# A change to a kernel

A Trainium2 kernel in raw Bass. Each change is traced through the code before it is run; then its result is given, and at the end why.

## The inputs

The reference program's inputs, by name, type and shape:

~~~text
x: float32 [16, 128, 256]
ctx_1024: float32 [16, 128, 256]
L0_attn_Wk: float32 [256, 256]
L0_attn_Wv: float32 [256, 256]
L0_attn_Wo: float32 [256, 256]
L0_attn_freqs: float32 [256]
L0_ffn_router_w: float32 [8, 256]
L0_ffn_up_proj: float32 [8, 256, 512]
L0_ffn_down_proj: float32 [8, 256, 256]
~~~

## The kernel

This version passes the check below. Parts that the changes do not touch are left out, as marked.

~~~python
from contextlib import ExitStack
import numpy as np
import concourse.bass as bass
from concourse import mybir
ALU = mybir.AluOpType
ACT = mybir.ActivationFunctionType
AX_X = mybir.AxisListType.X
F32 = mybir.dt.float32
F32R = mybir.dt.float32r
F16 = mybir.dt.float16
I32 = mybir.dt.int32
P = 128
B, T, D = 16, 128, 256
KC = D // P
PAIRS = B // 2
E, DH = 8, 256
TOPK = 2
N = B * T
TILES = (N * TOPK + E * (P - 1)) // P
# ... lines 20 to 23 left out
ROUND = 12582912.0
TWO_PI = 2.0 * np.pi
TURN_HI = 6.28125
TURN_MID = float(np.float32(np.round((TWO_PI - TURN_HI) * 2.0 ** 21) / 2.0 ** 21))
TURN_LO = float(np.float32(TWO_PI - TURN_HI - TURN_MID))
SIN_MAX = 3.1415925
EB, LB = 10, 6
# ... lines 31 to 39 stand in the diff
C_NEG = C_CODE + TOPK * B
C_END = C_NEG + TOPK * B
H_STRICT, H_ONES, H_ROW = 0, P, 2 * P
H_END = 3 * P
W_UP, W_DOWN = 0, KC * 2 * DH
W_END = W_DOWN + KC * D
# ... lines 46 to 52 stand in the diff
def shape_constants():
    i = np.arange(P)
# ... lines 55 to 72 left out
def decoder_block(nc, x, xT, ctxt, ctxT, wvT, woT, freq, routerT, weights, consts, halves, out):
    with ExitStack() as scope:
        def sb(name, shape, dt=F32):
            return scope.enter_context(nc.sbuf_tensor(name, shape, dt))
# ... lines 77 to 80 left out
        const = sb("const", [P, C_END])
# ... lines 82 to 86 left out
        angle = sb("angle", [P, 2, D])
        turns = sb("turns", [P, 2, D])
# ... lines 89 to 101 stand in the diff
            return space[:, taken[0] - words:taken[0]].bitcast(dt)
        work = space[:, 0:8 * 2 * D].rearrange("p (a b n) -> p a b n", a=4, b=2)
# ... lines 104 to 107 left out
        back = sb("back", [P, 2, 2, D])
# ... lines 109 to 136 left out
        st3 = sb("st3", [P, PAIRS, 2, 6])
        mv3 = sb("mv3", [P, PAIRS, 2, 2])
        sd3 = sb("sd3", [P, PAIRS, 2])
        rs3 = sb("rs3", [P, PAIRS, 2])
        shift3 = sb("shift3", [P, PAIRS, 2])
        shift1, shift2 = sb("shift1", [P, 2]), sb("shift2", [P, 2])
        eps3 = sb("eps3", [P, 1])
        half = sb("half", [P, H_END], F16)
# ... lines 145 to 152 left out
        pick = sb("pick", [P, TOPK * B, E])
# ... lines 154 to 161 left out
        need = sb("need", [P, E])
        upto = [sb(f"upto{n}", [P, 2 * E]) for n in range(4)]
        placed = sb("placed", [P, TOPK * B, E])
        rank = sb("rank", [P, TOPK * B])
        tile_in = sb("tile_in", [P, TOPK * B])
        tile_from = sb("tile_from", [P, TOPK * B])
        part = sb("part", [P, TOPK * B])
        tile_no = sb("tile_no", [P, TOPK * B])
        row_no = sb("row_no", [P, TOPK * B])
        beyond = sb("beyond", [P, NE])
# ... lines 172 to 181 stand in the diff
        tile_is_l = part_of_space(TOPK * B * LT // 2, F16).rearrange("p (n r) -> p n r", r=LT)
        code = sb("code", [P, TILES])
        coded = sb("coded", [P, TILES])
# ... lines 185 to 191 stand in the diff
        expert_idx = sb("expert_idx", [P, TILES], I32)
        xs_hi, xs_lo, hid_hi, hid_lo = ([parts[:, RING * n + s, :, :] for s in range(RING)] for n in range(4))
# ... lines 194 to 200 left out
        p_c = ps("p_c", [P, 2, 2, D])
        p_y = ps("p_y", [P, 2, D])
        p_t = ps("p_t", [P, 2, KC, T])
        p_s = ps("p_s", [P, 2 * D])
        p_a = ps("p_a", [P, 2, D])
# ... lines 206 to 209 left out
        r2_7 = [p_c[:, 1, 0, :], p_v[:, 0, :]]
        plog_7 = p_c[:, 0, 0, 0:2 * E].rearrange("p (q e) -> p q e", q=2)
        scores = p_s[:, 0:2 * T].rearrange("p (q s) -> p q s", q=2)
        rowsum = p_r[:, 0:2]
        plog = p_r[:, 64:64 + 2 * E].rearrange("p (q e) -> p q e", q=2)
# ... lines 215 to 223 stand in the diff
        p_down = [p_s[:, 0:D], p_a[:, 0, :], p_r[:, 0:D]]
        rs3_again = p_a[:, 1, 0:2 * PAIRS].rearrange("p (j q) -> p j q", q=2)
        tri = const[:, C_TRI:C_TRI + P]
        ident = const[:, C_IDENT:C_IDENT + P]
        decay = const[:, C_DECAY:C_DECAY + P].rearrange("p (a s) -> p a s", a=1).to_broadcast([P, 2, T])
# ... lines 229 to 233 left out
        gate_ok, row_no_ok, row_hot2_ok = sem("gate_ok"), sem("row_no_ok"), sem("row_hot2_ok")
        off_ok, row_hot3_ok, tile_is_ok = sem("off_ok"), sem("row_hot3_ok"), sem("tile_is_ok")
        second_ok, first_row_ok, rank_ok = sem("second_ok"), sem("first_row_ok"), sem("rank_ok")
        route, shift_ok, exp_ok, chosen_ok, place_ok = (sem(n) for n in (
            "route", "shift_ok", "exp_ok", "chosen_ok", "place_ok"))
        row_hot_ok, tile_hot_ok, inv_ok, index_ok, x2_saved = (sem(n) for n in (
            "row_hot_ok", "tile_hot_ok", "inv_ok", "index_ok", "x2_saved"))
        xs_ok = [sem(f"xs_ok{s}") for s in range(HELD)]
# ... lines 242 to 246 left out
        put_ok = [sem(f"put_ok{s}") for s in range(HELD)]
        y_back = [sem(f"y_back{j}") for j in range(PAIRS)]
        gates_saved, gate_at_ok = sem("gates_saved"), sem("gate_at_ok")
        r3_ok, st3_ok, mv3_ok, sd3_ok, rs3_ok, shift3_ok, res_ok, res2_ok = (sem(n) for n in (
            "r3_ok", "st3_ok", "mv3_ok", "sd3_ok", "rs3_ok", "shift3_ok", "res_ok", "res2_ok"))
        out_ok = sem("out_ok")
# ... lines 253 to 260 left out
        clear_ok = sem("clear_ok")
# ... lines 262 to 275 left out
        def pipeline(engine, step, first=-1):
# ... lines 277 to 291 left out
        def _(sp):
            def flat(v):
# ... lines 294 to 328 left out
            sp.dma_start(const[:], consts).then_inc(const_in, 16)
# ... lines 330 to 332 left out
            sp.dma_start(half[:], halves).then_inc(half_in, 16)
# ... lines 334 to 336 left out
            for q in range(2):
                sp.dma_start(gate_rows[:, EB // 2:, q, :], freqs[:, 0:TOPK * LB // 2].rearrange("p (j c) -> p j c", c=TOPK)).then_inc(
# ... lines 339 to 347 left out
            def store_gates(first, end):
                for q in range(2):
                    sp.dma_start(gate_rows[:, first // 2:end // 2, q, :],
                                 gate_pair[:].rearrange("p (j q) c -> p j q c", q=2)[:, first // 2:end // 2, q, :]).then_inc(
                                     gates_saved, 16)
            sp.wait_ge(gate_ok, 2)
            store_gates(0, EB)
            for s in range(2):
                sp.wait_ge(x2_out[s], 64)
            sp.sem_inc(x2_saved, 1)
# ... lines 358 to 371 stand in the diff
                    sp.wait_ge(res2_ok, j - BY_DVE + 1)
                    sp.dma_start(out[j][:, D:], res[:, j, 1, :]).then_inc(out_ok, 16)
            sp.wait_ge(out_ok, 16 * (2 * PAIRS - BY_DVE))
        @block.tensor
        def _(pe):
# ... lines 377 to 389 left out
            def step(i, s, has):
# ... lines 391 to 412 left out
                if has(1):
                    first = not has(0)
# ... lines 415 to 554 left out
            def above(place, b, new):
                return nc.tensor.matmul(place, half[:, H_ONES:H_ONES + P],
                                        chosen[:, b:b + 1, :].to_broadcast([P, place.shape[1], E]),
                                        start=new, stop=True, skip_group_check=True)
# ... lines 559 to 590 left out
            for c in range(TOPK):
                names = range(c * EB, (c + 1) * EB)
                for n in names:
                    if n in ACT_EARLY:
                        pe.wait_ge(row_hot3_ok, ACT_EARLY.index(n) + 1)
                    elif n in POOL_EARLY:
                        pe.wait_ge(row_hot2_ok, POOL_EARLY.index(n) + 1)
                    else:
                        pe.wait_ge(row_hot_ok, DVE_EARLY.index(n) + 1)
                    if n == 0:
                        pe.wait_ge(logits_ok, 8)
                    last = nc.tensor.matmul(inv_e[c], row_hot[:, n, :], tile_is_e[:, n, :],
                                            start=(n == names[0]), stop=(n == names[-1]))
            last.then_inc(inv_ok, 1)
# ... lines 605 to 612 stand in the diff
            def split_product(dst, lhs_hi, lhs_lo, col, width, start):
                n = 0
# ... lines 615 to 627 left out
            def tile(k, at, has):
# ... lines 629 to 642 left out
                if has(0):
# ... lines 644 to 647 left out
                    if k == 2:
                        pe.wait_ge(rank_ok, 2)
# ... lines 650 to 657 left out
                if has(-2):
# ... lines 659 to 662 left out
                    if k == 2:
                        pe.wait_ge(rank_ok, 2)
                    if k == LATE_INVERSE:
                        pe.wait_ge(tile_is_ok, 3)
                        for c in range(TOPK):
                            names = [*range(c * EB, (c + 1) * EB), *range(NE + c * LB, NE + (c + 1) * LB)]
# ... lines 669 to 676 stand in the diff
                        pe.wait_ge(gather_ok, 2)
                    split_product(p_down[s], hid_hi[s], hid_lo[s], W_DOWN, D, down_at).then_inc(down_ok, 1)
            tile_pipeline(tile)
        @block.vector
# ... lines 681 to 686 stand in the diff
            count = [0]
# ... lines 688 to 700 left out
            def arguments(h):
# ... lines 702 to 706 left out
                nc.vector.tensor_scalar(angle[:, h, :], t, SIN_MAX, -SIN_MAX, ALU.min, ALU.max).then_inc(sine_ok, 1)
# ... lines 708 to 714 left out
            def statistics(j, src, st, mv, r_ok, st_ok, mv_ok):
                dve.wait_ge(r_ok, j + 1)
                for q in range(2):
                    nc.vector.bn_stats(st[:, q, :], src[:, q, :]).then_inc(st_ok, 1)
                dve.wait_ge(st_ok, 2 * j + 2)
                dve.sem_inc(carried, 1)
                for q in range(2):
                    nc.vector.bn_aggr(mv[:, q, :], st[:, q, :]).then_inc(mv_ok, 1)
# ... lines 723 to 742 left out
            def note(name, ins):
                links[0] += 1
                noted[name] = links[0]
                ins.then_inc(route, 1)
            def after_op(name):
                dve.wait_ge(route, noted[name])
            def select(g, c, part):
                first, end = (0, EB) if g == 0 else (EB, B)
# ... lines 751 to 777 left out
            def gates(first, end, part):
                b = slice(first, end)
                if part == 0:
                    dve.wait_ge(exp_ok, 1 if first == 0 else 2)
                    note("tsum", nc.vector.tensor_tensor(tsum[:, b], expd[:, 0, b], expd[:, 1, b], ALU.add))
                elif part == 1:
                    note("gdiff", nc.vector.tensor_tensor(gdiff[:, b], expd[:, 1, b], expd[:, 0, b], ALU.subtract))
                elif part == 2:
                    after_op("tsum")
                    note("tinv", nc.vector.reciprocal(tinv[:, b], tsum[:, b]))
                elif part == 3:
                    after_op("gdiff")
                    after_op("tinv")
                    nc.vector.scalar_tensor_tensor(gate_pair[:, b, 1], gdiff[:, b], 2.0, tinv[:, b], ALU.mult, ALU.mult).then_inc(gate_ok, 1)
                else:
                    after_op("tinv")
                    nc.vector.scalar_tensor_tensor(gate_pair[:, b, 0], expd[:, 0, b], 2.0, tinv[:, b], ALU.mult, ALU.mult).then_inc(gate_ok, 1)
            def make_row(n):
                nc.vector.tensor_scalar(row_hot[:, n, :], half[:, H_ROW:H_ROW + P], row_no[:, n:n + 1],
                                        const[:, C_CODE + n:C_CODE + n + 1], ALU.is_equal, ALU.mult).then_inc(row_hot_ok, 1)
            def running(n):
                by = 2 ** n
                after_op("upto")
                note("upto", nc.vector.tensor_tensor(upto[n + 1][:, E:], upto[n][:, E:], upto[n][:, E - by:2 * E - by], ALU.add))
# ... lines 802 to 845 left out
            def offset(shift, mv, rs, shift_ok):
# ... lines 847 to 885 left out
            nc.vector.reciprocal(vinv[:], vmax[:]).then_inc(vinv_ok, 1)
# ... lines 887 to 889 left out
            nc.vector.reciprocal(rs2[:], sd2[:]).then_inc(rs2_ok, 1)
# ... lines 891 to 903 left out
            nc.vector.reciprocal(vinv[:], vmax[:]).then_inc(vinv_ok, 1)
# ... lines 905 to 908 left out
            dve.wait_ge(c_ok[1], 64)
# ... lines 910 to 916 stand in the diff
            root(sd2, rs2, sd2_ok, rs2_ok, 6)
            offset(shift2, mv2, rs2, shift2_ok)
            shift_by_top(0, EB)
# ... lines 920 to 930 left out
            note("tile_in", nc.vector.tensor_scalar(tile_in[:, 0:NE], part[:, 0:NE], ROUND, -ROUND, ALU.add, ALU.add))
            after_op("tile_in")
            nc.vector.scalar_tensor_tensor(row_no[:, 0:NE], tile_in[:, 0:NE], -float(P), rank[:, 0:NE],
                                           ALU.mult, ALU.add).then_inc(row_no_ok, 1)
# ... lines 935 to 937 left out
            nc.vector.tensor_scalar(need[:], place_e[:, EB, :], -HALF, 1.0 / P, ALU.add, ALU.mult).then_inc(rank_ok, 1)
            dve.wait_ge(rank_ok, 1)
            note("upto", nc.vector.tensor_scalar(upto[0][:, E:], need[:], ROUND, -ROUND, ALU.add, ALU.add))
            running(0)
            dve.wait_ge(row_no_ok, 1)
# ... lines 943 to 961 left out
            note("tile_from", nc.vector.tensor_tensor(tile_from[:, 0:NE], ends[:, 0, :], tile_in[:, 0:NE], ALU.add))
            after_op("tile_from")
            note("beyond", nc.vector.tensor_tensor(beyond[:], tile_from[:, 0:NE], ends[:, 1, :], ALU.is_ge))
            after_op("beyond")
            note("tile_no", nc.vector.scalar_tensor_tensor(tile_no[:, 0:NE], beyond[:], HIDE, tile_from[:, 0:NE], ALU.mult, ALU.add))
            after_op("tile_no")
# ... lines 968 to 971 left out
            note("past", nc.vector.tensor_tensor(past[:, 0:ET, :], const[:, C_ROW:C_ROW + ET].unsqueeze(2).to_broadcast([P, ET, E]),
                                                 caps[:, 1:2, :].to_broadcast([P, ET, E]), ALU.is_ge))
            select(1, 0, 0)
            after_op("past")
            note("expert", nc.vector.tensor_reduce(expert[:, 0:ET], past[:, 0:ET, :], AX_X, ALU.add))
            select(1, 0, 1)
            after_op("expert")
            nc.vector.tensor_scalar(expert_idx[:, 0:ET], expert[:, 0:ET], float(E - 1), float(W_END), ALU.min, ALU.mult).then_inc(
                index_ok, 1)
            select(1, 0, 2)
            def numbers(inv, tiles):
                note("code", nc.vector.tensor_copy(code[:, tiles], inv[0]))
                after_op("code")
                nc.vector.tensor_tensor(gather_idx[:, tiles], inv[1], code[:, tiles], ALU.add).then_inc(gather_ok, 1)
            def targets(inv, tiles, part_no):
                if part_no == 0:
                    note("coded", nc.vector.tensor_tensor(coded[:, tiles], inv[1], code[:, tiles], ALU.add))
                    nc.vector.tensor_scalar(second[:, tiles], inv[1], 0.0, None, ALU.is_gt).then_inc(second_ok, 1)
                elif part_no == 1:
                    after_op("coded")
                    dve.wait_ge(second_ok, 1 if tiles.start == 0 else 2)
# ... lines 993 to 1006 left out
            shift_by_top(EB, B)
# ... lines 1008 to 1010 left out
                targets(inv_e, early, part_no)
# ... lines 1012 to 1089 stand in the diff
                    dve.wait_ge(xhi_ok, k + 2)
                    nc.vector.tensor_tensor(xs_lo[s], p_xt, xs_hi[s].bitcast(F32), ALU.subtract).then_inc(xlo_ok, 1)
# ... lines 1092 to 1098 left out
                if has(-1):
                    s, _ = at(-1)
                    dve.wait_ge(hhi_ok, k)
                    nc.vector.tensor_tensor(hid_lo[s], p_ht, hid_hi[s].bitcast(F32), ALU.subtract).then_inc(hlo_ok, 1)
                if has(-2):
                    row = xs[(k - 2) % HELD][:, 0:D]
                    dve.wait_ge(down_ok, k - 1)
                    dve.wait_ge(gate_at_ok, k - 1)
                    nc.vector.scalar_tensor_tensor(row, p_down[at(-2)[0]], gate_at[:, k - 2:k - 1], row,
# ... lines 1108 to 1133 stand in the diff
            act.wait_ge(eps_ok, 2)
            nc.scalar.activation(unused[:], eps[:], ACT.Sin)
            act.wait_ge(wv_in, 16)
            nc.scalar.activation(wv_hi, wv[:], ACT.Copy).then_inc(wvhi_ok, 1)
            for h in range(2):
# ... lines 1139 to 1142 left out
                nc.scalar.activation(rotor[:, h, 1, :], angle[:, h, :], ACT.Sin).then_inc(rotor_ok, 1)
                act.wait_ge(cosine_ok, h + 1)
                nc.scalar.activation(rotor[:, h, 0, :], rem[:, h, :], ACT.Sin).then_inc(rotor_ok, 1)
            def step(i, s, has):
                if has(-1):
                    act.wait_ge(mv1_ok, 2 * i)
                    nc.scalar.activation(sd1[:], mv1[:, :, 1], ACT.Sqrt, bias=eps[:]).then_inc(sd1_ok, 1)
                    act.wait_ge(t1_ok, i)
                    nc.scalar.activation(x1T[:], p_t[:], ACT.Copy).then_inc(x1T_ok, 1)
                if has(-2):
                    act.wait_ge(mv2_ok, 2 * i - 2)
                    nc.scalar.activation(sd2[:], mv2[:, :, 1], ACT.Sqrt, bias=eps[:]).then_inc(sd2_ok, 1)
                if has(-1):
                    act.wait_ge(sum_ok, i)
                    nc.scalar.activation(vabs[:], rowsum, ACT.Abs).then_inc(vabs_ok, 1)
# ... lines 1158 to 1184 left out
            nc.scalar.activation(vabs[:], rowsum, ACT.Abs).then_inc(vabs_ok, 1)
            act.wait_ge(mv2_ok, 12)
            nc.scalar.activation(sd2[:], mv2[:, :, 1], ACT.Sqrt, bias=eps[:]).then_inc(sd2_ok, 1)
# ... lines 1188 to 1195 left out
            nc.scalar.activation(vabs[:], rowsum, ACT.Abs).then_inc(vabs_ok, 1)
# ... lines 1197 to 1201 left out
            nc.scalar.activation(cs[:, 0, :], c_in[1][:, 0, :], ACT.Copy, scale=vinv[:, 0:1]).then_inc(cs_ok, 1)
            act.wait_ge(mv2_ok, 14)
            nc.scalar.activation(sd2[:], mv2[:, :, 1], ACT.Sqrt, bias=eps[:]).then_inc(sd2_ok, 1)
# ... lines 1205 to 1211 left out
            nc.scalar.activation(sd1[:], mv1[:, :, 1], ACT.Sqrt, bias=eps[:]).then_inc(sd1_ok, 1)
# ... lines 1213 to 1216 left out
            normalised(1, x2[1], r2_7[1], rs1, shift1).then_inc(x2b_ok, 1)
            nc.scalar.activation(unused[:], eps[:], ACT.Exp)
# ... lines 1219 to 1229 stand in the diff
                    distance(ACT_EARLY[place + 1], place + 1)
                make_row(ACT_EARLY[place], place)
            act.wait_ge(half_in, 16)
            act.wait_ge(row_no_ok, 1)
            distance(ACT_EARLY[0], 0)
            early_row(0)
            act.wait_ge(shift_ok, 1)
            nc.scalar.activation(expd[:, :, 0:EB], shifted[:, :, 0:EB], ACT.Exp).then_inc(exp_ok, 1)
# ... lines 1238 to 1245 left out
            nc.scalar.activation(expd[:, :, EB:], shifted[:, :, EB:], ACT.Exp).then_inc(exp_ok, 1)
            nc.scalar.activation(unused[:], eps[:], ACT.Silu)
            def tile(k, at, has):
                if has(1):
# ... lines 1250 to 1252 left out
                    gates = xs[(k + 1) % HELD][:, D:ROW]
                    if k == -1 or k + 1 == ET:
                        act.wait_ge(second_ok, 1 if k == -1 else 2)
                    nc.scalar.activation(gate_at[:, k + 1:k + 2], second[:, k + 1:k + 2], ACT.Identity,
                                         scale=gates[:, 1:2], bias=gates[:, 0:1]).then_inc(gate_at_ok, 1)
# ... lines 1258 to 1270 left out
                if 0 <= k < len(ACT_LATE):
                    if k == 0:
                        act.wait_ge(row_no_ok, 2)
                    distance(ACT_LATE[k], len(ACT_EARLY) + k)
# ... lines 1275 to 1289 stand in the diff
            pool.wait_ge(wvhi_ok, 1)
            pool.wait_ge(cosine_ok, 1)
            nc.gpsimd.tensor_tensor(wv_lo, wv[:], wv_hi.bitcast(F32), ALU.subtract).then_inc(wvlo_ok, 1)
            def step(i, s, has):
                if has(0):
# ... lines 1295 to 1297 left out
                    nc.gpsimd.tensor_tensor(got, back[:, :, 0, :].rearrange("p q (k t) -> p q k t", k=KC),
                                            back[:, :, 1, :].rearrange("p q (k t) -> p q k t", k=KC), ALU.add).then_inc(got_ok, 1)
# ... lines 1300 to 1307 left out
                if has(2):
                    pool.wait_ge(xThi_ok, i + 2)
                    nc.gpsimd.tensor_tensor(xT_lo, xT_in[s], xT_hi.bitcast(F32), ALU.subtract).then_inc(xTlo_ok, 1)
                if has(0):
                    pool.wait_ge(hi_ok, i + 1)
                    nc.gpsimd.tensor_tensor(w_lo[:, bass.ds(i, 1), :].rearrange("p a n -> p (a n)"), w_in[s],
                                            w_hi[:, bass.ds(i, 1), :].rearrange("p a n -> p (a n)").bitcast(F32),
                                            ALU.subtract).then_inc(lo_ok, 1)
            pipeline(pool, step)
            for q in range(2):
# ... lines 1318 to 1320 left out
                nc.gpsimd.tensor_tensor(got[:, q, :, :], back[:, q, 0, :].rearrange("p (k t) -> p k t", k=KC),
                                        back[:, q, 1, :].rearrange("p (k t) -> p k t", k=KC), ALU.add).then_inc(
                                            first_got_ok if q == 0 else got_ok, 1)
            pool.wait_ge(hi_ok, 8)
            nc.gpsimd.tensor_tensor(w_lo[:, PAIRS - 1, :], w_in[1], w_hi[:, PAIRS - 1, :].bitcast(F32),
                                    ALU.subtract).then_inc(lo_ok, 1)
# ... lines 1327 to 1329 left out
            for q in range(2):
                last = nc.gpsimd.tensor_tensor(cs[:, q, :], c_in[0][:, q, :], vinv[:, q:q + 1].to_broadcast([P, D]), ALU.mult)
# ... lines 1332 to 1340 stand in the diff
                nc.gpsimd.indirect_dma_start(xs[k % HELD], None, x2_dram,
                                             bass.IndirectOffsetOnAxis(ap=gather_idx[:, k:k + 1], axis=0)).then_inc(
                                                 xs_ok[k % HELD], 16)
            pool.wait_ge(x2_saved, 1)
# ... lines 1345 to 1355 stand in the diff
                if k + 3 >= ET and has(3):
                    gather(k + 3)
                if k == 2 or k == ET + 2:
                    pool.wait_ge(scatter_ok, 1 if k == 2 else 2)
                if has(-2):
                    s = (k - 2) % HELD
                    pool.wait_ge(ys_ok, k - 1)
# ... lines 1363 to 1372 stand in the diff
    from concourse import mybir as _mybir
    from concourse.bass_utils import run_bass_kernel_spmd as _run
    a = {k: _np.asarray(v) for k, v in inputs.items()}
    def rows(v):
        return v.reshape(PAIRS, 2, T, D).transpose(0, 2, 1, 3).reshape(PAIRS, P, 2 * D)
# ... lines 1378 to 1381 left out
    consts, halves = shape_constants()
# ... lines 1383 to 1404 left out
~~~

## The check

Each version is built for the chip and then run in the instruction-level simulator with its race detector on. The run must end, and the outputs must be finite and agree with the reference within bounds. A version can fail by a data race, a semaphore race, a deadlock, NaN or inf, wrong values, a read of memory that it has not written, or a refusal by the build. The simulator fills memory that was never written with NaN and refuses most reads of bytes that still belong to an earlier tile.

## Change 1, to the kernel above

~~~diff
--- before.py
+++ after.py
@@ -31,9 +31,12 @@
 NE, NL = TOPK * EB, TOPK * LB
 ET = -(-(EB * T * TOPK - E * (P - 1)) // P)
 LT = TILES - ET
-LATE_INVERSE = 8
+LATE_INVERSE = 9
+GROUPS = 3
+FIRST_DONE, NEXT_DONE = ((b * T * TOPK + E * (P - 1)) // P for b in (EB, B - 2))
+LEAD = 16
 ACT_EARLY, POOL_EARLY, DVE_EARLY = (0, 1, 2, 3, 10, 11, 12, 13), (4, 5, 6, 7, 14, 15, 16), (8, 9, 17, 18, 19)
-ACT_LATE, DVE_LATE = (20, 21, 22, 23, 24, 26, 27, 28), (25, 29, 30, 31)
+ACT_LATE, POOL_LATE = (20, 21, 22, 23, 24, 26, 27, 28, 29), (25, 30, 31)
 C_DECAY, C_TRI, C_IDENT, C_ONE, C_ROW = 0, P, 2 * P, 3 * P, 3 * P + 1
 C_PREF = C_ROW + P
 C_CODE = C_PREF + E
@@ -46,7 +49,8 @@
 LATE = 6
 RING = 3
 ROW = D + TOPK
-HELD = 8
+HELD = 13
+AHEAD = 9
 BY_DVE = 6
 HALF = 63.5
 HIDE = 64.0
@@ -89,13 +93,13 @@
         rem = sb("rem", [P, 2, D])
         rotor = sb("rotor", [P, 2, 2, D])
         keep = sb("keep", [P, PAIRS * 2 * D])
-        res = keep[:].rearrange("p (j q d) -> p j q d", q=2, d=D)
         xs = [keep[:, s * ROW:(s + 1) * ROW] for s in range(HELD)]
         w_in = [keep[:, s * W_END:(s + 1) * W_END] for s in range(2)]
         x_in = [keep[:, 2 * W_END + s * 2 * D:2 * W_END + (s + 1) * 2 * D].rearrange("p (q d) -> p q d", q=2)
                 for s in range(2)]
         space = sb("space", [P, PAIRS * TOPK * 2 * D])
         y_all = space[:].rearrange("p (j q c d) -> p j q c d", j=PAIRS, q=2, c=TOPK)
+        res = y_all[:, :, :, 0, :]
         taken = [8 * 2 * D]
         def part_of_space(words, dt=F32):
             taken[0] += words
@@ -172,10 +176,21 @@
         later = sb("later", [P, TOPK * B])
         caps = sb("caps", [P, 2, E])
         full = sb("full", [P, E])
-        offset_e = sb("offset_e", [P, E])
+        need_l = sb("need_l", [P, 2, E])
+        before_ceil = sb("before_ceil", [P, E])
+        looks = sb("looks", [P, 5, E])
+        offsets = sb("offsets", [P, 2, E])
+        run = [sb(f"run{n}", [P, LEAD + GROUPS * E]) for n in range(6)]
+        wanted = turns[:].rearrange("p h d -> p (h d)")[:, 0:5 * NL * E].rearrange("p (w n e) -> p w n e", w=5, e=E)
+        found = sb("found", [P, 5, NL])
+        passed = sb("passed", [P, 2, NL])
+        moved = sb("moved", [P, 2, NL])
+        partial = [sb(f"partial{n}", [P, NL]) for n in range(2)]
+        flat = sb("flat", [P, LT])
+        wraps = [sb(f"wraps{n}", [P, LT]) for n in range(3)]
         bounds = turns[:].rearrange("p h d -> p (h d)")[:, 0:2 * NE * E].rearrange("p (w n e) -> p w n e", w=2, e=E)
         ends = sb("ends", [P, 2, NE])
-        off = back[:].rearrange("p q h d -> p (q h d)").bitcast(F16)[:, 0:(len(ACT_EARLY) + len(ACT_LATE)) * P].rearrange(
+        off = back[:].rearrange("p q h d -> p (q h d)").bitcast(F16)[:, 0:2 * len(ACT_EARLY) * P].rearrange(
             "p (n r) -> p n r", r=P)
         row_hot = part_of_space(TOPK * B * P // 2, F16).rearrange("p (n r) -> p n r", r=P)
         tile_is_e = part_of_space(NE * ET // 2, F16).rearrange("p (n r) -> p n r", r=ET)
@@ -185,7 +200,8 @@
         twice = sb("twice", [P, TILES])
         second = sb("second", [P, TILES])
         padding = sb("padding", [P, TILES])
-        past = angle[:].rearrange("p h d -> p (h d)")[:, 0:TILES * E].rearrange("p (t e) -> p t e", e=E)
+        past_l = angle[:].rearrange("p h d -> p (h d)").bitcast(F16)[:, 0:LT * GROUPS * E].rearrange("p (t e) -> p t e", e=GROUPS * E)
+        past = angle[:].rearrange("p h d -> p (h d)")[:, 0:ET * E].rearrange("p (t e) -> p t e", e=E)
         expert = sb("expert", [P, TILES])
         gather_idx = sb("gather_idx", [P, TILES], I32)
         scatter_idx = sb("scatter_idx", [P, TILES], I32)
@@ -215,9 +231,9 @@
         p_idle = {"c": p_c[:, 0, 0, P:2 * P], "t": p_t[:, 0, 0, :]}
         step_angle, step_turns = [back[:, 0, 0, :], p_a[:, 0, :]], [turns[:, 0, :], p_a[:, 1, :]]
         place_e = p_s[:, 0:(EB + 1) * E].rearrange("p (b e) -> p b e", e=E)
-        place_l = p_c[:, 1, 0, 0:(LB + 1) * E].rearrange("p (b e) -> p b e", e=E)
+        place_l = p_c[:, 1, 0, 0:(LB + 2) * E].rearrange("p (b e) -> p b e", e=E)
         inv_e = [p_a[:, 0, 0:ET], p_r[:, 0:ET]]
-        inv_l = [p_s[:, D:D + LT], p_s[:, D + LT:D + 2 * LT]]
+        inv_l = [p_a[:, 1, 0:LT], p_a[:, 1, LT:2 * LT]]
         p_up = [p_v[:], p_c[:, 0, :, :], p_c[:, 1, :, :]]
         p_xt = p_y[:].rearrange("p q d -> p (q d)")[:, 0:D].rearrange("p (k t) -> p k t", k=KC)
         p_ht = p_t[:, 0, :, :]
@@ -358,14 +374,23 @@
             sp.wait_ge(gate_ok, 4)
             sp.wait_ge(first_row_ok, 48)
             store_gates(EB, B)
-            for s in range(HELD):
-                sp.wait_ge(put_ok[s], 16 * len(range(s, TILES, HELD)))
-            for j in range(PAIRS):
+            def wait_for_tiles(tiles):
+                for s in range(HELD):
+                    sp.wait_ge(put_ok[s], 16 * len(range(s, tiles, HELD)))
+            def load_pair(j):
                 sp.dma_start(y_all[:, j, :, :, :].rearrange("p q c d -> p (q c d)"), y_pairs[j]).then_inc(y_back[j], 16)
+            for j in range(EB // 2):
+                wait_for_tiles(FIRST_DONE + j)
+                load_pair(j)
+            for j in range(EB // 2, PAIRS - 1):
+                wait_for_tiles(NEXT_DONE)
+                load_pair(j)
+            wait_for_tiles(TILES)
+            load_pair(PAIRS - 1)
             for j in range(PAIRS):
                 if j < BY_DVE:
                     sp.wait_ge(res_ok, 2 * j + 2)
-                    sp.dma_start(out[j], res[:, j, :, :].rearrange("p q d -> p (q d)")).then_inc(out_ok, 16)
+                    sp.dma_start(out[j].rearrange("p (q d) -> p q d", q=2), res[:, j, :, :]).then_inc(out_ok, 16)
                 else:
                     sp.wait_ge(res_ok, BY_DVE + j + 1)
                     sp.dma_start(out[j][:, 0:D], res[:, j, 0, :]).then_inc(out_ok, 16)
@@ -605,8 +630,11 @@
             keep_busy(8, ident, "t")
             pe.wait_ge(chosen_ok, 2)
             before(place_l[:, 0:LB, :], EB, B, False)
-            for b in range(EB, B):
-                last = above(place_l[:, b - EB + 1:, :], b, False)
+            for b in range(EB, B - 2):
+                above(place_l[:, b - EB + 1:, :], b, False)
+            above(place_l[:, LB - 1:LB, :], B - 2, False)
+            for b in range(B - 2, B):
+                last = above(place_l[:, LB + 1:, :], b, False)
             last.then_inc(place_ok, 1)
             keep_busy(4, ident, "t")
             pe.wait_ge(index_ok, 1)
@@ -669,8 +697,8 @@
                             for n in names:
                                 if n in ACT_LATE:
                                     pe.wait_ge(row_hot3_ok, len(ACT_EARLY) + ACT_LATE.index(n) + 1)
-                                elif n in DVE_LATE:
-                                    pe.wait_ge(row_hot_ok, len(DVE_EARLY) + DVE_LATE.index(n) + 1)
+                                elif n in POOL_LATE:
+                                    pe.wait_ge(row_hot2_ok, len(POOL_EARLY) + POOL_LATE.index(n) + 1)
                                 nc.tensor.matmul(inv_l[c], row_hot[:, n, :], tile_is_l[:, n, :],
                                                  start=(n == names[0]), stop=(n == names[-1]))
                     if k == LATE_INVERSE + 3:
@@ -681,6 +709,8 @@
         def _(dve):
             for n in range(4):
                 nc.vector.memset(upto[n][:], 0.0).then_inc(clear_ok, 1)
+            for n in range(6):
+                nc.vector.memset(run[n][:, 0:LEAD], 0.0).then_inc(clear_ok, 1)
             nc.vector.memset(eps[:], EPS).then_inc(eps_ok, 1)
             nc.vector.memset(eps3[:], 4.0 * EPS).then_inc(eps_ok, 1)
             dve.wait_ge(freq_in, 16)
@@ -910,7 +940,7 @@
             nc.vector.tensor_scalar(cs[:, 1, :], c_in[1][:, 1, :], vinv[:, 1:2], None, ALU.mult).then_inc(csb_ok, 1)
             dve.wait_ge(x2_ok, 6)
             moments(6, st2, mv2, st2_ok, mv2_ok)
-            dve.wait_ge(clear_ok, 4)
+            dve.wait_ge(clear_ok, 10)
             dve.wait_ge(place_ok, 1)
             note("placed", nc.vector.tensor_tensor(placed[:, 0:NE, :].rearrange("p (c b) e -> p c b e", c=TOPK), picks[0],
                                                    place_e[:, 0:EB, :].unsqueeze(1).to_broadcast([P, TOPK, EB, E]), ALU.mult))
@@ -1012,78 +1042,120 @@
             dve.wait_ge(place_ok, 2)
             note("placed", nc.vector.tensor_tensor(placed[:, NE:, :].rearrange("p (c b) e -> p c b e", c=TOPK), picks[1],
                                                    place_l[:, 0:LB, :].unsqueeze(1).to_broadcast([P, TOPK, LB, E]), ALU.mult))
-            nc.vector.tensor_scalar(need[:], place_l[:, LB, :], HALF, 1.0 / P, ALU.add, ALU.mult).then_inc(rank_ok, 1)
+            nc.vector.tensor_scalar(need_l[:], place_l[:, LB:, :], HALF, 1.0 / P, ALU.add, ALU.mult).then_inc(rank_ok, 1)
             after_op("placed")
             note("rank", nc.vector.tensor_reduce(rank[:, NE:], placed[:, NE:, :], AX_X, ALU.add))
             dve.wait_ge(rank_ok, 2)
-            note("tiles", nc.vector.tensor_scalar(offset_e[:], need[:], ROUND, -ROUND, ALU.add, ALU.add))
+            note("looks", nc.vector.tensor_scalar(looks[:, 2:4, :], need_l[:], ROUND, -ROUND, ALU.add, ALU.add))
             def late_routing(k):
                 if k == -1:
                     note("full", nc.vector.tensor_tensor(full[:], caps[:, 1, :], caps[:, 0, :], ALU.subtract))
+                    note("ceil", nc.vector.tensor_scalar(before_ceil[:], need[:], 2 * HALF / P, ROUND, ALU.add, ALU.add))
                     after_op("rank")
                     note("part", nc.vector.tensor_scalar(part[:, NE:], rank[:, NE:], -HALF, 1.0 / P, ALU.add, ALU.mult))
-                    after_op("full")
-                    note("upto", nc.vector.tensor_tensor(upto[0][:, E:], offset_e[:], full[:], ALU.subtract))
+                    after_op("ceil")
+                    note("looks", nc.vector.tensor_scalar(looks[:, 1, :], before_ceil[:], -ROUND, None, ALU.add))
                     after_op("part")
                     note("tile_in", nc.vector.tensor_scalar(tile_in[:, NE:], part[:, NE:], ROUND, -ROUND, ALU.add, ALU.add))
-                    running(0)
-                    after_op("tile_in")
+                    after_op("looks")
+                    note("run", nc.vector.tensor_tensor(run[0][:, LEAD:LEAD + E], looks[:, 1, :], full[:], ALU.subtract))
+                    note("run", nc.vector.tensor_tensor(run[0][:, LEAD + E:].rearrange("p (g e) -> p g e", e=E),
+                                                        looks[:, 2:4, :], looks[:, 1:3, :], ALU.subtract))
                     nc.vector.scalar_tensor_tensor(row_no[:, NE:], tile_in[:, NE:], -float(P), rank[:, NE:],
                                                    ALU.mult, ALU.add).then_inc(row_no_ok, 1)
                 if k == 0:
-                    running(1)
-                    note("later", nc.vector.tensor_scalar(later[:, NE:], tile_in[:, NE:], HIDE, None, ALU.add))
-                    running(2)
+                    for n in range(5):
+                        by = 2 ** n
+                        after_op("run")
+                        note("run", nc.vector.tensor_tensor(run[n + 1][:, LEAD:], run[n][:, LEAD:],
+                                                            run[n][:, LEAD - by:LEAD - by + GROUPS * E], ALU.add))
+                if k == 1:
                     note("later", nc.vector.scalar_tensor_tensor(later[:, 0:NE], beyond[:], HIDE, tile_in[:, 0:NE], ALU.mult, ALU.add))
-                if k == 1:
-                    after_op("upto")
-                    note("offset", nc.vector.scalar_tensor_tensor(offset_e[:], upto[3][:, E - 1:2 * E - 1], -HIDE, full[:],
-                                                                  ALU.add, ALU.subtract))
+                    after_op("run")
+                    note("offset", nc.vector.tensor_tensor(looks[:, 0, :], run[5][:, LEAD - 1:LEAD - 1 + E], full[:], ALU.subtract))
+                    note("offsets", nc.vector.tensor_tensor(offsets[:], run[5][:, LEAD - 1 + E:LEAD - 1 + GROUPS * E].rearrange(
+                        "p (g e) -> p g e", e=E), looks[:, 1:3, :], ALU.subtract))
+                    after_op("offsets")
+                    note("delta", nc.vector.tensor_tensor(looks[:, 3, :], offsets[:, 0, :], looks[:, 0, :], ALU.subtract))
+                    note("delta", nc.vector.tensor_tensor(looks[:, 4, :], offsets[:, 1, :], offsets[:, 0, :], ALU.subtract))
+                if k == 2:
+                    after_op("delta")
+                    note("wanted", nc.vector.tensor_tensor(wanted, pick[:, NE:, :].unsqueeze(1).to_broadcast([P, 5, NL, E]),
+                                                           looks[:].unsqueeze(2).to_broadcast([P, 5, NL, E]), ALU.mult))
                     gates(EB, B, 0)
-                    after_op("offset")
-                    note("placed", nc.vector.tensor_tensor(placed[:], pick[:], offset_e[:].unsqueeze(1).to_broadcast([P, TOPK * B, E]),
-                                                           ALU.mult))
-                if k == 2:
+                if k == 3:
+                    after_op("wanted")
+                    note("found", nc.vector.tensor_reduce(found[:], wanted, AX_X, ALU.add))
+                    gates(EB, B, 1)
+                if k == 4:
+                    after_op("found")
+                    note("passed", nc.vector.tensor_tensor(passed[:], tile_in[:, NE:].unsqueeze(1).to_broadcast([P, 2, NL]),
+                                                           found[:, 1:3, :], ALU.is_ge))
+                    note("partial", nc.vector.tensor_tensor(partial[0][:], found[:, 0, :], tile_in[:, NE:], ALU.add))
+                    after_op("passed")
+                    note("moved", nc.vector.tensor_tensor(moved[:], passed[:], found[:, 3:5, :], ALU.mult))
+                    gates(EB, B, 2)
+                    after_op("moved")
+                    note("partial", nc.vector.tensor_tensor(partial[1][:], partial[0][:], moved[:, 0, :], ALU.add))
+                    after_op("partial")
+                    note("tile_no", nc.vector.tensor_tensor(tile_no[:, NE:], partial[1][:], moved[:, 1, :], ALU.add))
+                if k == 5:
+                    note("placed", nc.vector.tensor_tensor(placed[:, 0:NE, :], pick[:, 0:NE, :],
+                                                           looks[:, 0:1, :].to_broadcast([P, NE, E]), ALU.mult))
+                    gates(EB, B, 3)
                     after_op("placed")
-                    note("tile_from", nc.vector.tensor_reduce(tile_from[:], placed[:], AX_X, ALU.add))
-                    gates(EB, B, 1)
-                    gates(EB, B, 2)
+                    note("tile_from", nc.vector.tensor_reduce(tile_from[:, 0:NE], placed[:, 0:NE, :], AX_X, ALU.add))
+                    gates(EB, B, 4)
                     after_op("tile_from")
-                    note("tile_no", nc.vector.tensor_tensor(tile_no[:], tile_from[:], later[:], ALU.add))
-                if k == 3 or k == 4:
-                    rows = slice(0, TOPK * B // 2) if k == 3 else slice(TOPK * B // 2, TOPK * B)
+                    note("tile_no", nc.vector.scalar_tensor_tensor(tile_no[:, 0:NE], tile_from[:, 0:NE], -HIDE, later[:, 0:NE],
+                                                                   ALU.add, ALU.add))
+                if k == 6 or k == 7:
+                    rows = slice(0, TOPK * B // 2) if k == 6 else slice(TOPK * B // 2, TOPK * B)
                     after_op("tile_no")
                     nc.vector.tensor_tensor(tile_is_l[:, rows, :],
                                             half[:, H_ROW:H_ROW + LT].unsqueeze(1).to_broadcast([P, TOPK * B // 2, LT]),
                                             tile_no[:, rows].unsqueeze(2).to_broadcast([P, TOPK * B // 2, LT]),
                                             ALU.is_equal).then_inc(tile_is_ok, 1)
-                if k == 4:
-                    dve.wait_ge(row_no_ok, 2)
-                if k == 5:
-                    make_row(DVE_LATE[0])
-                    make_row(DVE_LATE[1])
-                if k == 6:
-                    make_row(DVE_LATE[2])
-                    gates(EB, B, 3)
-                if k == 7:
-                    make_row(DVE_LATE[3])
-                    gates(EB, B, 4)
+                if k == 8:
+                    note("past", nc.vector.tensor_tensor(past_l, const[:, C_ROW:C_ROW + LT].unsqueeze(2).to_broadcast([P, LT, GROUPS * E]),
+                                                         run[5][:, LEAD:].unsqueeze(1).to_broadcast([P, LT, GROUPS * E]), ALU.is_ge))
                 if k == LATE_INVERSE:
                     numbers(inv_l, late)
                     targets(inv_l, late, 0)
                 if k == LATE_INVERSE + 1:
-                    note("past", nc.vector.tensor_tensor(past[:, 0:LT, :],
-                                                         const[:, C_ROW:C_ROW + LT].unsqueeze(2).to_broadcast([P, LT, E]),
-                                                         upto[3][:, E:].unsqueeze(1).to_broadcast([P, LT, E]), ALU.is_ge))
                     after_op("past")
-                    note("expert", nc.vector.tensor_reduce(expert[:, ET:], past[:, 0:LT, :], AX_X, ALU.add))
+                    note("flat", nc.vector.tensor_reduce(flat[:], past_l, AX_X, ALU.add))
                 if k == LATE_INVERSE + 2:
+                    after_op("flat")
+                    note("wraps", nc.vector.tensor_scalar(wraps[0][:], flat[:], float(E), -float(E), ALU.is_ge, ALU.mult))
+                    note("wraps", nc.vector.tensor_scalar(wraps[1][:], flat[:], 2.0 * E, -float(E), ALU.is_ge, ALU.mult))
+                    after_op("wraps")
+                    note("wrap", nc.vector.tensor_tensor(wraps[2][:], wraps[0][:], wraps[1][:], ALU.add))
+                    after_op("wrap")
+                    note("expert", nc.vector.tensor_tensor(expert[:, ET:], flat[:], wraps[2][:], ALU.add))
                     after_op("expert")
                     nc.vector.tensor_scalar(expert_idx[:, ET:], expert[:, ET:], float(E - 1), float(W_END),
                                             ALU.min, ALU.mult).then_inc(index_ok, 1)
+                if k == LATE_INVERSE + 3:
                     targets(inv_l, late, 1)
-                if k == LATE_INVERSE + 3:
+                if k == LATE_INVERSE + 4:
                     targets(inv_l, late, 2)
+                if k == TILES:
+                    pair_stats(0)
+                if k == TILES + 1:
+                    pair_stats(1)
+                    pair_moments(0)
+                    pair_stats(2)
+                    pair_moments(1)
+                    pair_moments(2)
+            def pair_stats(j):
+                dve.wait_ge(r3_ok, j + 1)
+                for q in range(2):
+                    nc.vector.bn_stats(st3[:, j, q, :], res[:, j, q, :]).then_inc(st3_ok, 1)
+            def pair_moments(j):
+                dve.wait_ge(st3_ok, 2 * j + 2)
+                for q in range(2):
+                    nc.vector.bn_aggr(mv3[:, j, q, :], st3[:, j, q, :]).then_inc(mv3_ok, 1)
             def tile(k, at, has):
                 if has(1):
                     s, _ = at(1)
@@ -1108,26 +1180,37 @@
                                                    ALU.mult, ALU.add).then_inc(ys_ok, 1)
                 late_routing(k)
             tile_pipeline(tile)
-            for j in range(PAIRS + 1):
-                if j < PAIRS:
-                    dve.wait_ge(r3_ok, j + 1)
-                    for q in range(2):
-                        nc.vector.bn_stats(st3[:, j, q, :], res[:, j, q, :]).then_inc(st3_ok, 1)
-                if j > 0:
-                    dve.wait_ge(sd3_ok, j)
-                    nc.vector.reciprocal(rs3_again[:, j - 1, :], sd3[:, j - 1, :]).then_inc(rs3_ok, 1)
-                    nc.vector.reciprocal(rs3[:, j - 1, :], sd3[:, j - 1, :]).then_inc(rs3_ok, 1)
-                if j < PAIRS:
-                    dve.wait_ge(st3_ok, 2 * j + 2)
-                    for q in range(2):
-                        nc.vector.bn_aggr(mv3[:, j, q, :], st3[:, j, q, :]).then_inc(mv3_ok, 1)
-                if j > 0:
-                    dve.wait_ge(rs3_ok, 2 * j)
-                    nc.vector.scalar_tensor_tensor(shift3[:, j - 1, :], mv3[:, j - 1, :, 0], -1.0, rs3_again[:, j - 1, :],
-                                                   ALU.mult, ALU.mult).then_inc(shift3_ok, 1)
-                if j > BY_DVE:
-                    nc.vector.tensor_scalar(res[:, j - 1, 1, :], res[:, j - 1, 1, :], mv3[:, j - 1, 1, 0:1],
-                                            rs3[:, j - 1, 1:2], ALU.subtract, ALU.mult).then_inc(res2_ok, 1)
+            batches = [0]
+            def pair_scales(first, end):
+                js = slice(first, end)
+                batches[0] += 1
+                dve.wait_ge(sd3_ok, batches[0])
+                nc.vector.reciprocal(rs3_again[:, js, :], sd3[:, js, :]).then_inc(rs3_ok, 1)
+                nc.vector.reciprocal(rs3[:, js, :], sd3[:, js, :]).then_inc(rs3_ok, 1)
+                dve.wait_ge(rs3_ok, 2 * batches[0])
+                nc.vector.scalar_tensor_tensor(shift3[:, js, :], mv3[:, js, :, 0], -1.0, rs3_again[:, js, :],
+                                               ALU.mult, ALU.mult).then_inc(shift3_ok, 1)
+            def second_half(j):
+                nc.vector.tensor_scalar(res[:, j, 1, :], res[:, j, 1, :], mv3[:, j, 1, 0:1], rs3[:, j, 1:2],
+                                        ALU.subtract, ALU.mult).then_inc(res2_ok, 1)
+            pair_scales(0, 3)
+            pair_stats(3)
+            pair_stats(4)
+            pair_moments(3)
+            pair_moments(4)
+            pair_stats(5)
+            pair_scales(3, 5)
+            pair_stats(6)
+            pair_moments(5)
+            pair_moments(6)
+            pair_scales(5, 7)
+            second_half(6)
+            dve.wait_ge(y_back[7], 16)
+            nc.vector.tensor_tensor(res[:, 7, :, :], y_all[:, 7, :, 0, :], y_all[:, 7, :, 1, :], ALU.add).then_inc(r3_ok, 1)
+            pair_stats(7)
+            pair_moments(7)
+            pair_scales(7, 8)
+            second_half(7)
         @block.scalar
         def _(act):
             act.dma_start(wv[:], wvT).then_inc(wv_in, 16)
@@ -1219,11 +1302,11 @@
             act.wait_ge(t2_ok, 8)
             nc.scalar.activation(x1T[:], p_t[:], ACT.Copy).then_inc(x2T_ok, 1)
             def distance(n, place):
-                nc.scalar.activation(off[:, place, :], half[:, H_ROW:H_ROW + P], ACT.Abs, scale=-1.0,
+                nc.scalar.activation(off[:, place % (2 * len(ACT_EARLY)), :], half[:, H_ROW:H_ROW + P], ACT.Abs, scale=-1.0,
                                      bias=row_no[:, n:n + 1]).then_inc(off_ok, 1)
             def make_row(n, place):
                 act.wait_ge(off_ok, place + 1)
-                nc.scalar.activation(row_hot[:, n, :], off[:, place, :], ACT.Relu, scale=const[:, C_NEG + n:C_NEG + n + 1],
+                nc.scalar.activation(row_hot[:, n, :], off[:, place % (2 * len(ACT_EARLY)), :], ACT.Relu, scale=const[:, C_NEG + n:C_NEG + n + 1],
                                      bias=const[:, C_CODE + n:C_CODE + n + 1]).then_inc(row_hot3_ok, 1)
             def early_row(place):
                 if place + 1 < len(ACT_EARLY):
@@ -1275,15 +1358,29 @@
                     make_row(ACT_LATE[k], len(ACT_EARLY) + k)
             tile_pipeline(tile)
             nc.scalar.activation(unused[:], eps[:], ACT.Sqrt)
-            for j in range(PAIRS + 1):
-                if j < PAIRS:
-                    act.wait_ge(mv3_ok, 2 * j + 2)
-                    nc.scalar.activation(sd3[:, j, :], mv3[:, j, :, 1], ACT.Sqrt, bias=eps3[:]).then_inc(sd3_ok, 1)
-                if j > 0:
-                    act.wait_ge(shift3_ok, j)
-                    for q in range(2 if j <= BY_DVE else 1):
-                        nc.scalar.activation(res[:, j - 1, q, :], res[:, j - 1, q, :], ACT.Identity,
-                                             scale=rs3[:, j - 1, q:q + 1], bias=shift3[:, j - 1, q:q + 1]).then_inc(res_ok, 1)
+            def pair_roots(first, end):
+                act.wait_ge(mv3_ok, 2 * end)
+                nc.scalar.activation(sd3[:, first:end, :], mv3[:, first:end, :, 1], ACT.Sqrt, bias=eps3[:]).then_inc(sd3_ok, 1)
+            def pair_rows(j, halves):
+                for q in range(halves):
+                    nc.scalar.activation(res[:, j, q, :], res[:, j, q, :], ACT.Identity,
+                                         scale=rs3[:, j, q:q + 1], bias=shift3[:, j, q:q + 1]).then_inc(res_ok, 1)
+            pair_roots(0, 3)
+            act.wait_ge(shift3_ok, 1)
+            pair_rows(0, 2)
+            pair_rows(1, 2)
+            pair_rows(2, 2)
+            pair_roots(3, 5)
+            act.wait_ge(shift3_ok, 2)
+            pair_rows(3, 2)
+            pair_rows(4, 2)
+            pair_roots(5, 7)
+            act.wait_ge(shift3_ok, 3)
+            pair_rows(5, 2)
+            pair_rows(6, 1)
+            pair_roots(7, 8)
+            act.wait_ge(shift3_ok, 4)
+            pair_rows(7, 1)
         @block.gpsimd
         def _(pool):
             nc.gpsimd.memset(key[:], 0.0).then_inc(zeros_ok, 1)
@@ -1332,9 +1429,14 @@
             last.then_inc(cs_ok, 1)
             pool.wait_ge(half_in, 16)
             pool.wait_ge(row_no_ok, 1)
-            for n in POOL_EARLY:
+            def make_row(n):
                 nc.gpsimd.tensor_scalar(row_hot[:, n, :], half[:, H_ROW:H_ROW + P], row_no[:, n:n + 1],
                                         const[:, C_CODE + n:C_CODE + n + 1], ALU.is_equal, ALU.mult).then_inc(row_hot2_ok, 1)
+            def add_pair(j):
+                pool.wait_ge(y_back[j], 16)
+                nc.gpsimd.tensor_tensor(res[:, j, :, :], y_all[:, j, :, 0, :], y_all[:, j, :, 1, :], ALU.add).then_inc(r3_ok, 1)
+            for n in POOL_EARLY:
+                make_row(n)
             def gather(k):
                 if k >= HELD:
                     pool.wait_ge(put_ok[k % HELD], 16 * (k // HELD))
@@ -1345,11 +1447,9 @@
             pool.wait_ge(gates_saved, 32)
             pool.wait_ge(first_row_ok, 48)
             pool.wait_ge(gather_ok, 1)
-            for k in range(RING):
+            for k in range(AHEAD):
                 gather(k)
             def tile(k, at, has):
-                if k + 4 < ET:
-                    gather(k + 4)
                 if k + 3 == ET:
                     pool.wait_ge(gates_saved, 64)
                     pool.wait_ge(gather_ok, 2)
@@ -1363,10 +1463,17 @@
                     nc.gpsimd.indirect_dma_start(
                         y_dram, bass.IndirectOffsetOnAxis(ap=scatter_idx[:, k - 2:k - 1], axis=0),
                         xs[s][:, 0:D], None, bounds_check=TOPK * N - 1, oob_is_err=False).then_inc(put_ok[s], 16)
+                    if AHEAD + k - 2 < ET:
+                        gather(AHEAD + k - 2)
+                if 6 <= k < 6 + len(POOL_LATE):
+                    if k == 6:
+                        pool.wait_ge(row_no_ok, 2)
+                    make_row(POOL_LATE[k - 6])
+                if k >= TILES - 3:
+                    add_pair(k - TILES + 3)
             tile_pipeline(tile)
-            for j in range(PAIRS):
-                pool.wait_ge(y_back[j], 16)
-                nc.gpsimd.tensor_tensor(res[:, j, :, :], y_all[:, j, :, 0, :], y_all[:, j, :, 1, :], ALU.add).then_inc(r3_ok, 1)
+            for j in range(5, PAIRS - 1):
+                add_pair(j)
 def kernel(**inputs):
     import numpy as _np
     import concourse.bacc as _bacc
~~~

### Trace

1. Hunks in order.
- Constants: LATE_INVERSE 9, GROUPS 3, FIRST_DONE, NEXT_DONE, LEAD 16, nine ACT_LATE names, POOL_LATE replaces DVE_LATE.
- HELD 13, AHEAD 9.
- `res` moves from `keep` to the c=0 half of `y_all` in `space`.
- New SBUF tensors; `wanted` on `turns`, `past_l` on `angle`, `off` cut to 16 places.
- `place_l` gets 8 rows; `inv_l` moves to `p_a[:, 1]`.
- SP loads pairs early on `put_ok` counts.
- PE: late `above` rows split; the late inverse waits on `row_hot2_ok`.
- DVE: six memsets, `clear_ok` 10, `late_routing` rewritten, final norm batched, pair 7 added on DVE.
- ACT: `off` index modulo 16, batched roots and rows.
- Pool: late rows, gathers ahead, `add_pair`.

2. Numbers. TILES = 5112//128 = 39, ET = ceil(1544/128) = 13, LT = 26, NE = 20, NL = 12. FIRST_DONE = 3576//128 = 27, NEXT_DONE = 4600//128 = 35. `xs` takes 13×258 = 3354 of 4096 words. `wanted` takes 480 of 512 words, `past_l` 624 of 1024 fp16. The widest shift, by = 16, starts at column 0 of `run[4]`, and the memsets write columns 0..15 under `clear_ok` 10. All views fit. From `has(1)` and `has(-2)`, k runs from -1 to 40; `tile_pipeline` itself is left out.

3. `place_l`. b = 10..13 add into rows b-9..7, b = 14 into row 5, b = 14 and 15 into row 7. Row 6 counts b < 14 and row 7 all, as `need_l` reads them. The lines that first fill `place_l` with early counts are left out.

4. `late_routing(-1)` on DVE, with `route` at value n after the first `note("looks")`:
- `full` n+1, `ceil` n+2, wait on `rank`.
- `part` n+3, wait n+2, `looks[:, 1]` n+4.
- wait n+3, `tile_in[:, NE:]` written, n+5.
- `after_op("looks")` waits n+4; the two `run[0]` writes are n+6 and n+7.

Do the `run` writes have their inputs? They read `full` (n+1), `looks[:, 2:4]` (n or earlier) and `looks[:, 1]` (n+4); the wait for n+4 covers all three.

5. The next instruction is `scalar_tensor_tensor(row_no[:, NE:], tile_in[:, NE:], -float(P), rank[:, NE:], ...)`. Which wait orders it after the write of `tile_in[:, NE:]`? The removed block held `after_op("tile_in")` directly before it, and the early path still has it. In the new block the highest value waited before this read is n+4, while the write completes at n+5. No other engine relays it, since `row_no_ok` is raised by the reader itself. The Trainium skill, "VectorE: DVE Perf Modes", warns that the drain between two DVE ops does not make a same-engine read-after-write safe and that the compiler treats it as needing a semaphore. It also measured that one intervening op removed the stale read, and two stand here, so the values may well be right. That is timing and no semaphore edge. The pair is a write and a read of the same SBUF bytes with no wait covering it, on every schedule, at k = -1.

6. Rest of `late_routing`. k=0: each step waits the latest `run`, which also covers n+5 from then on. k=1: `after_op("offsets")` covers `offset` too, and the old read of `looks[:, 3]` lies before `after_op("run")`. k=2: `after_op("delta")` is the second delta. k=4: `partial[0]` is noted before `moved`, which is waited. k=5: `later` is older than `tile_from`. k=6, 7: the latest `tile_no` covers both halves. k=10, 11: `past`, `flat`, `wraps`, `wrap` and `expert` are each waited. The chain holds there.

7. `inv_l` in `p_a`, one 2048-byte bank shared with `p_down[1]`. At k = 9 the down product is tile 7; with RING = 3 that is slot 1, the same bank (`at` is left out). The inverse matmuls precede that product, and matmuls complete in program order (the Trainium skill, "TensorE: Matmul & The Clock Gate"). DVE's `wait_ge(down_ok, k - 1)` therefore covers `numbers(inv_l, late)`. Each `start` clears bits only, after the previous group has ended. The next write of the bank is at k = 12 behind `gather_ok` 2. The wait that also covers `targets(..., 0)` is left out.

8. Deadlock in the tile loop? PE at k = 9 needs `tile_is_ok` 3 (DVE k = 6, 7), `row_hot3_ok` 17 (ACT k = 8) and `row_hot2_ok` 10 (Pool k = 8). Pool's k = 8 needs `ys_ok` 7, hence PE's k = 8 only. Gathers: 0..8 ahead, 9..12 at k = 2..5, 13 at k = 10 behind `gather_ok` 2 (DVE k = 9) and `put_ok[0]` 16 (scatter at k = 2). `gates_saved` 64 follows `gate_ok` 4 at k = 5. `scatter_ok` 2 is raised at k = 13 if part 2 of `targets` raises it, and is waited at k = 15. PE's wait for `index_ok` 2, now raised at k = 11, is left out. No cycle shows in the printed lines.

9. `off` place 16 wraps to 0 at k = 8. The last reader of place 0 is ACT's first early row, which PE waited through `row_hot3_ok` before any tile product that ACT later consumes.

10. Early loads. `wait_for_tiles(27)` asks 48 on slot 0 and 32 on the others. Early tokens fill at most 27 tiles and those of b < 14 at most 35, so pairs 0..4 and 5..6 are complete. One scatter per slot is in flight, because `gather` waits `put_ok` first. Pair loads read `y_dram` while later scatters write other rows; whether the detector judges an indirect scatter by rows the Trainium skill does not say. The loads overwrite `space`, 1024 words a pair; where `parts` lives is left out.

11. Tail. `add_pair` gives j = 0..4 at k = 36..40, then 5 and 6. DVE at k = 40 needs `r3_ok` 3, from Pool's k = 38, which needs no DVE step later than k = 38. DVE's own increment comes after `pair_stats(6)` has waited 7, so value 8 is unambiguous. `mv3_ok` 6, 10, 14, 16 match four roots and four `shift3_ok`. `res_ok` reaches 12 at pair 5, then 13 and 14, as SP waits. `second_half` follows the `rs3_ok` wait. The counts agree.

12. Weighing. The uncovered read of `tile_in[:, NE:]` in step 5 is present on every schedule and comes at k = -1, before the tile loop is under way. The overlap of pair loads with scatters in step 10 is only possible, comes later, and would be of the same kind. The forecast is that the race detector reports a data race on `tile_in` between two VectorE instructions; a pass would need it to accept the two intervening ops as ordering.

Verdict before the run: it fails with a data race (chance of passing: 14 in 100).

### Result

The version failed with a data race.

~~~text
RaceCondition: Single-core race (core 0)
READ(tile_in) without proper synchronization with prior op WRITE(tile_in) which is DVE instruction #286, but this READ is only synchronized with DVE instructions through #285.
Prior Instruction I-3542 : DVE TensorScalarPtr wait:S[route]>=52 out=[dt.float32@tile_in_set+20:[[32, 128], [1, 12]]] in=[dt.float32@part_set+20:[[32, 128], [1, 12]], 12582912, -12582912] op0=AluOpType.add reverse0=False op1=AluOpType.add reverse1=False apply_transpose=False is_tensor_scalar_addr=False is_scalar_tensor_tensor=False is_tensor_tensor_scan=False negate_second_output=False  update:S[route]++1
Current Instruction I-3546 : DVE TensorScalarPtr out=[dt.float32@row_no_set+20:[[32, 128], [1, 12]]] in=[dt.float32@tile_in_set+20:[[32, 128], [1, 12]], -128, dt.float32@rank_set+20:[[32, 128], [1, 12]]] op0=AluOpType.mult reverse0=False op1=AluOpType.add reverse1=False apply_transpose=False is_tensor_scalar_addr=False is_scalar_tensor_tensor=True is_tensor_tensor_scan=False negate_second_output=False  update:S[row_no_ok]++1
~~~

## Trying a fix

Step 5 found it. The message's write I-3542 is DVE #286, the note of `tile_in[:, NE:]`; the read I-3546 fills `row_no[:, NE:]`, synchronized only through #285, `looks[:, 1, :]`. The repair restores the dropped `after_op("tile_in")` directly before that read.

~~~diff
--- before.py
+++ after.py
@@ -1062,4 +1062,5 @@
                     note("run", nc.vector.tensor_tensor(run[0][:, LEAD + E:].rearrange("p (g e) -> p g e", e=E),
                                                         looks[:, 2:4, :], looks[:, 1:3, :], ALU.subtract))
+                    after_op("tile_in")
                     nc.vector.scalar_tensor_tensor(row_no[:, NE:], tile_in[:, NE:], -float(P), rank[:, NE:],
                                                    ALU.mult, ALU.add).then_inc(row_no_ok, 1)
~~~

The added wait takes `route` to the value raised by the `tile_in` write, so the read is covered. That write is already issued ahead of the wait on the same queue, so no deadlock arises, and no count or space changes. The printed remainder of `late_routing` waits for each input. A second fault may still show where pair loads overlap scatters or reuse `space`, since left-out lines decide both. A pass is more likely than not. Chance of passing: 72 in 100.

The patched version passed the check.

The run confirms that a wait for the `tile_in` write directly before the `row_no` read closes the reported race, and that no second fault stops the check; the patched version was not run on a chip. The patch cures the fault and gives up no part of the change: the wait holds the `row_no` op, and with it the VectorE instructions queued behind it, until the `tile_in` write has completed. The forecast left the overlap of pair loads with scatters and the reuse of `space` open, resting on left-out lines.

## Why change 1 failed

The deciding rule behind the message: on VectorE a read needs a wait or an explicit drain that covers the earlier write even on the same engine, and intervening instructions do not count. Before the change, `after_op("tile_in")` directly before this read protected it.

On the chip the case is unclear (not run). By the skill page that step 5 names, one intervening DVE op removed the stale read, and two stand here, so the checker refuses what that measurement suggests would read correctly.

The trace in hindsight. The forecast was right, and step 5 decided it. One slip stands in step 1: "`off` cut to 16 places" is false, since `off` already had 8 + 8 = 16 places before the change; the change holds it at 16 while the places in use grow to 17. The waits listed in step 6 hold, and step 10's "1024 words a pair" recounts right (8192/8). Steps 2, 3, 7, 8 and 10 rested on left-out lines (`tile_pipeline`, `at`, the first fill of `place_l`, the `index_ok` wait, `parts`). The patched version differs by one line from the failing one, so the doubts about early pair loads beside scatters, `inv_l` sharing a bank with `p_down[1]` and deadlock do not fail the simulator check; that settles nothing about the chip.

To carry over. When a chain of VectorE ops ordered by a counting semaphore is rewritten or interleaved, list the waits of the removed block and check for each read that a wait reaches the value of its producer's increment. A wait on the op noted just before the producer does not cover it, and intervening ops do not satisfy the race detector.
